# A change to a kernel

A Trainium2 kernel in Tile. Each change is traced through the code before it is run; then its result is given, and at the end why.

## The inputs

From the reference program:

~~~python
kernel_name = 'mk_flamingo_gated_d4_seqx_r8_1a2d3a'
~~~

The reference program's inputs, by name, type and shape:

~~~text
x: float32 [128, 64, 128]
ctx_768: float32 [128, 64, 96]
mask_BxS2_bk0: bool [128, 64]
mask_BxS2_bf1: bool [128, 64]
g_xattn: float32 [4]
g_ffn: float32 [4]
L0_xattn_W_q: float32 [128, 512]
L0_xattn_W_k: float32 [96, 512]
L0_xattn_W_v: float32 [96, 512]
L0_xattn_W_o: float32 [512, 128]
L0_xattn_b_o: float32 [128]
L0_ffn_sim_matrix: float32 [128, 16]
L0_ffn_gates: float32 [16]
L0_ffn_q_proj: float32 [16, 128, 64]
L0_ffn_k_proj: float32 [16, 128, 64]
L0_ffn_v_proj: float32 [16, 128, 64]
L0_ffn_o_proj: float32 [16, 64, 128]
L1_xattn_Wq: float32 [128, 512]
L1_xattn_Wk: float32 [96, 512]
L1_xattn_Wv: float32 [96, 512]
L1_xattn_Wo: float32 [512, 128]
L1_xattn_bo: float32 [128]
L1_ffn_w_freq_real: float32 [128, 128]
L1_ffn_w_freq_imag: float32 [128, 128]
L1_ffn_bias: float32 [128]
L2_xattn_Wq: float32 [128, 128]
L2_xattn_bq: float32 [128]
L2_xattn_Wk: float32 [96, 128]
L2_xattn_bk: float32 [128]
L2_xattn_Wv: float32 [96, 128]
L2_xattn_bv: float32 [128]
L2_xattn_Wo: float32 [128, 128]
L2_xattn_bo: float32 [128]
L2_ffn_gate_w: float32 [32, 128]
L2_ffn_gate_bias: float32 [32]
L2_ffn_expert_gate: float32 [32, 64, 128]
L2_ffn_expert_up: float32 [32, 64, 128]
L2_ffn_expert_down: float32 [32, 128, 64]
L2_ffn_shared_gate: float32 [128, 128]
L2_ffn_shared_up: float32 [128, 128]
L2_ffn_shared_down: float32 [128, 128]
L3_xattn_g_norm: float32 [128]
L3_xattn_null_kv: float32 [2, 64]
L3_xattn_Wq: float32 [128, 1024]
L3_xattn_Wkv: float32 [96, 2048]
L3_xattn_Wout: float32 [1024, 128]
L3_xattn_g_out: float32 [128]
L3_ffn_U1: float32 [128, 32]
L3_ffn_V1: float32 [32, 512]
L3_ffn_b1: float32 [512]
L3_ffn_U2: float32 [512, 32]
L3_ffn_V2: float32 [32, 128]
L3_ffn_b2: float32 [128]
~~~

## The kernel

This version passes the check below. Parts that the changes do not touch are left out, as marked.

~~~python
from contextlib import ExitStack
import numpy as np
import concourse.bass as bass
import concourse.tile as tile
from concourse import bass_utils, mybir
from concourse._compat import with_exitstack
F32 = mybir.dt.float32
U8 = mybir.dt.uint8
U32 = mybir.dt.uint32
AF = mybir.ActivationFunctionType
ALU = mybir.AluOpType
AX = mybir.AxisListType
P = 128
NB, SQ, DM = 128, 64, 128
DC = 96
NTOK = NB * SQ
NT = NTOK // P
NP = NT // 2
NG = NT // 4
FMAX = float(np.finfo(np.float32).max)
EPS = 1e-5
class Cols:
    def __init__(self, **widths):
        self.at, n = {}, 0
        for k, w in widths.items():
            self.at[k] = (n, n + w)
            n += w
        self.n = n
# ... lines 29 to 38 stand in the diff
    "cst": Cols(ident=128, ones=128, iota=16, tri=16, causal=128),
    "row": Cols(gx=4, gf=4, b0=128, b1=128, b1f=128, b2=128, b3f=128, gates=16, gb=32, nk=64, go=128),
}
@with_exitstack
def flamingo_kernel(ctx: ExitStack, tc: tile.TileContext, a: dict, out: bass.AP):
    nc = tc.nc
    vec, act, pool, pe = nc.vector, nc.scalar, nc.gpsimd, nc.tensor
    const = ctx.enter_context(tc.tile_pool(name="const", bufs=1))
    wpool = ctx.enter_context(tc.tile_pool(name="weights", bufs=1))
    psum = ctx.enter_context(tc.tile_pool(name="psum", bufs=1, space=bass.MemoryType.PSUM))
    def bank(name):
        return psum.tile([P, 512], F32, tag="one", name=name, bufs=4)
    def banks(name):
        return psum.tile([P, 2, 512], F32, tag="two", name=name, bufs=2)
    def views(t, key):
        return {k: t[:, lo:hi] for k, (lo, hi) in LAY[key].at.items()}
    def weights(key, queue=nc.sync):
        tag = "wx" if key.endswith("x") else "wf"
        t = wpool.tile([P, LAY[key].n], F32, tag=tag, name=f"w_{key}")
        queue.dma_start(out=t, in_=a[key])
        return views(t, key)
    def load(t, key, lo, hi, rows=slice(None)):
        nc.sync.dma_start(out=t, in_=a[key][rows, lo:hi])
    cst_t = const.tile([P, LAY["cst"].n], F32, name="cst_t")
    cst = views(cst_t, "cst")
    ident = cst["ident"]
# ... lines 65 to 67 left out
    ctxT = const.tile([DC + 1, NTOK], F32, name="ctxT")
    x_out = out.rearrange("b s c -> (b s) c").rearrange("(t p) c -> p t c", p=P)
    W = {}
# ... lines 71 to 91 left out
        for lo, hi in ((512, 1024), (1024, 2048)):
# ... lines 93 to 95 left out
        for lo, hi in ((2048, 4096), (4096, 8192)):
# ... lines 97 to 99 left out
    tg = const.tile([P, 8], F32, name="tg")
    act.activation(tg, row_t[:, 0:8], AF.Tanh)
    gbias = {}
    def gated_bias(key):
        if key not in gbias:
            n = dict(b0=0, b1=1, b1f=5, b2=2, b3f=7, go=3)[key]
            gbias[key] = const.tile([P, DM], F32, name=f"gbias_{key}")
            dve.tensor_scalar(gbias[key], row[key], tg[:, n:n + 1], None, ALU.mult)
        return gbias[key]
    nhalf = const.tile([P, 4], F32, name="nhalf")
    pool.memset(nhalf, -0.5)
    def bc(ap, axis, n):
        shape = list(ap.shape)
        shape.insert(axis, n)
        return ap.unsqueeze(axis).to_broadcast(shape)
# ... lines 115 to 128 left out
    dve, actor, gps, mat, sp = engines = [InOrder(e) for e in (vec, act, pool, pe, nc.sync)]
    def opened(name, bufs=1, side=None):
        pl = tc.tile_pool(name=name, bufs=bufs, side=side, reuse_waits="tile")
        return pl
    RIGHT = "right"
# ... lines 134 to 136 left out
        def step(self):
            if self.front:
                self.front = next(self.gen)
# ... lines 140 to 143 left out
        def __init__(self, engines, wk, late, w, off, p, name, qs, ks, mask=None, null=None, vrows=DC):
# ... lines 145 to 148 left out
        def new(self, tag, shape, bufs=1):
            return self.home.get(tag, self.wk).tile(shape, F32, tag=tag, name=f"{tag}_{self.name}", bufs=bufs)
# ... lines 151 to 205 left out
        def power(self):
            s16 = self.s.rearrange("p a r k -> p (a r) k")
            self.act.activation(s16, s16, AF.Exp)
        def divide(self):
            s16 = self.s.rearrange("p a r k -> p (a r) k")
            den, rec = self.new("den", [P, 16]), self.new("rec", [P, 16])
            self.dve.tensor_reduce(den, s16, AX.X, ALU.add)
            self.dve.reciprocal(rec, den)
            self.at = self.s if self.null is None else self.new("at", [P, 8, 2, 64])
            self.pool.tensor_tensor(self.at.rearrange("p a r k -> p (a r) k"), s16[:, :, 0:64], bc(rec, 2, 64), ALU.mult)
        def turn(self):
            self.aT = self.new("aT", [P, 2, 4, P])
            for t in range(2):
                ps = bank(f"psa_{self.name}_{t}")
                for j in range(4):
                    self.pe.transpose(ps[:, j * P:(j + 1) * P], self.at[:, t * 4 + j].rearrange("p r k -> p (r k)"), ident)
                self.act.copy(self.aT[:, t].rearrange("p j q -> p (j q)"), ps)
# ... lines 223 to 247 left out
        def new(self, tag, shape, bufs=1):
            return self.wk.tile(shape, F32, tag=tag, name=f"{tag}_{self.name}", bufs=bufs)
# ... lines 250 to 292 left out
    def cross(key, gate, bias, masked, nxt, ahead, start, mixed=False):
        yield False
        w = W[key]
        with opened(f"{key}_3") as late, opened(f"{key}_2") as wk, opened(f"{key}_1") as one:
# ... lines 297 to 302 left out
            N = [Norm(engines, wk, f"{key}_{p}") for p in range(NP)]
            xp = [x[:, 2 * p:2 * p + 2, :] for p in range(NP)]
            def norm(p, N=N, bias=bias, tag="ln_xn"):
                N[p].scaled(xp[p], tag)
                gps.tensor_tensor(xp[p], xp[p], bc(gated_bias(bias), 1, 2), ALU.add)
            def add(p):
                ps = bank(f"pso_{key}_{p}")
                H[p].project(ps)
                add_pair(p, ps, gate)
# ... lines 312 to 356 left out
    def l0_ffn(ahead):
        w = W["l0f"]
        XS = 5
        with opened("l0f_0", side=RIGHT) as fr:
# ... lines 361 to 366 left out
            dve.tensor_tensor(sq, w["sim"], w["sim"], ALU.mult)
# ... lines 368 to 377 left out
            dve.tensor_tensor(simn[:, 0:16], w["sim"], sr, ALU.mult)
            yield True
            st = [{} for _ in range(NG)]
            def small(g, tag, shape, dt=F32, bufs=1):
                st[g][tag] = wk.tile(shape, dt, tag=tag, name=f"{tag}_l0f_{g}", bufs=bufs)
                return st[g][tag]
# ... lines 384 to 386 left out
            def big(g, tag, bufs=1):
                st[g][tag] = homes[tag in FRONT].tile([P, 512], F32, tag=HOME.get(tag, tag), name=f"{tag}_l0f_{g}", bufs=bufs)
                return st[g][tag]
# ... lines 390 to 406 left out
            def norm(g):
                t0 = 4 * g
                xn = big(g, "xn").rearrange("p (t c) -> p t c", c=P)
                for t in range(4):
                    actor.activation(xn[:, t, :], x[:, t0 + t, :], AF.Identity, bias=st[g]["nb"][:, t:t + 1],
                                   scale=st[g]["rr"][:, t:t + 1])
            def transposes(g):
                xn = st[g]["xn"].rearrange("p (t c) -> p t c", c=P)
                ps = bank(f"psx_l0f_{g}")
                for t in range(4):
                    mat.transpose(ps[:, t * P:(t + 1) * P], xn[:, t, :], ident)
                actor.copy(big(g, "xT", 3), ps)
# ... lines 419 to 426 left out
            def router(g):
# ... lines 428 to 437 left out
                m8, ix = small(g, "m8", [P, 4, 8]), small(g, "ix", [P, 4, 8], U32)
# ... lines 439 to 457 left out
            def spread(g):
# ... lines 459 to 465 left out
            def fetch(g):
                wv = st[g]["wd"].rearrange("(j r) q -> r j q", r=2)
# ... lines 468 to 484 left out
            with opened("l0f_2") as wk2, opened("l0f_wb") as wbp:
# ... lines 486 to 488 left out
                def weigh(g, c, flip):
                    xs = wk2.tile([P, 2, 512], F32, tag="xs", name=f"xs_l0f_{g}_{c}_{flip}", bufs=XS)
                    dve.tensor_tensor(xs, st[g][f"wb{c}{flip}"], bc(st[g]["xT"], 1, 2), ALU.mult)
                    st[g][f"xs{c}{flip}"] = xs
                def qkv(g, c):
# ... lines 494 to 496 left out
                    xs = [[st[g][f"xs{c}{flip}"][:, i, :] for flip in range(2)] for i in range(2)]
# ... lines 498 to 502 left out
                    for i in range(2):
                        j = 2 * c + i
                        for flip in range(2):
                            mat.matmul(acc[flip * 64:(flip + 1) * 64, 1, :], lhsT=w[("va", "vb")[flip]][:, j * 64:(j + 1) * 64],
                                       rhs=xs[i][flip], start=j == 0, stop=j == 7)
                def leave(g):
                    acc = st[g]["qkv"]
                    actor.activation(big(g, "qT")[0:64, :], acc[0:64, 0, :], AF.Copy, scale=0.125)
                    actor.copy(big(g, "kT")[0:64, :], acc[64:128, 0, :])
                    actor.copy(big(g, "vT"), acc[:, 1, :])
                def scores(g):
                    S = st[g]
                    ps = S["pss"] = bank(f"pss_l0f_{g}")
                    for t in range(4):
                        cols = slice(t * P, (t + 1) * P)
# ... lines 518 to 526 stand in the diff
                    m, den = small(g, "m", [P, 4]), small(g, "den", [P, 4])
                    dve.tensor_reduce(m, s, AX.X, ALU.max)
                    dve.tensor_scalar(m, m, -1.0, None, ALU.mult)
                    at = big(g, "at")
                    for t in range(4):
                        actor.activation(at[:, t * P:(t + 1) * P], s[:, t, :], AF.Exp, bias=m[:, t:t + 1], accum_out=den[:, t:t + 1])
                def divide(g):
                    S = st[g]
                    rec = small(g, "rec", [P, 4])
                    dve.reciprocal(rec, S["den"])
                    for t in range(4):
                        cols = slice(t * P, (t + 1) * P)
                        actor.activation(S["at"][:, cols], S["at"][:, cols], AF.Copy, scale=rec[:, t:t + 1])
                def turn(g):
                    S = st[g]
                    ps = bank(f"psa_l0f_{g}")
                    for t in range(4):
                        mat.transpose(ps[:, t * P:(t + 1) * P], S["at"][:, t * P:(t + 1) * P], ident)
                    actor.copy(big(g, "aT"), ps)
                def heads(g):
                    S = st[g]
# ... lines 548 to 554 stand in the diff
                    dve.tensor_tensor(mix, st[g][f"wb{c}0"], bc(st[g]["oT"], 1, 2), ALU.mult)
                    st[g][f"mix{c}"] = mix
                def experts(g, c):
                    if c == 0:
                        st[g]["yo"] = bank(f"psy_l0f_{g}")
                    for i in range(2):
                        j = 2 * c + i
                        mat.matmul(st[g]["yo"], lhsT=w["o"][:, j * P:(j + 1) * P], rhs=st[g][f"mix{c}"][:, i, :],
                                  start=j == 0, stop=j == 7)
                def rows(g):
                    actor.copy(big(g, "ys"), st[g]["yo"])
                def back(g):
                    ys = st[g]["ys"]
                    ps = st[g]["psback"] = bank(f"psback_l0f_{g}")
                    for t in range(4):
                        mat.transpose(ps[:, t * P:(t + 1) * P], ys[:, t * P:(t + 1) * P], ident)
                def add(g):
                    xs = x[:, 4 * g:4 * g + 4, :].rearrange("p t c -> p (t c)")
                    dve.scalar_tensor_tensor(xs, st[g]["psback"], tg[:, 4:5], xs, ALU.mult, ALU.add)
                    st[g].clear()
                PLAN = [
# ... lines 576 to 579 left out
                    (0, qkv, 3), (-1, mixed, 0), (-1, mixed, 1), (0, leave), (-1, experts, 0), (-1, mixed, 2),
                    (-1, experts, 1), (-1, mixed, 3), (-1, experts, 2), (1, weigh, 0, 0), (1, weigh, 0, 1),
                    (-1, experts, 3), (-1, rows), (3, statistics), (3, norm),
                ]
                fetch(0)
                weigh(0, 0, 0)
                weigh(0, 0, 1)
                for i in range(NG + 2):
                    for n, (lag, f, *more) in enumerate(PLAN):
                        if 0 <= i + lag < NG:
                            f(i + lag, *more)
                        if i == n == 0:
                            router(1)
                            spread(1)
                            fetch(1)
                    if i == 1:
# ... lines 596 to 795 stand in the diff
        BIG = 3.0e38
        ahead().step()
        with opened("l2f_0", 2, RIGHT) as fr:
            homes = {True: fr}
            MAIN = ("ys",)
            st = [{} for _ in range(NG)]
            def new(g, tag, shape, dt=F32, bufs=2):
                st[g][tag] = homes[tag not in MAIN].tile(shape, dt, tag=tag, name=f"{tag}_l2f_{g}", bufs=bufs)
                return st[g][tag]
            def statistics(g):
                sts, mv = new(g, "sts", [P, 4, 6]), new(g, "mv", [P, 4, 2])
                for t in range(4):
                    dve.bn_stats(sts[:, t, :], x[:, 4 * g + t, :])
                for t in range(4):
                    dve.bn_aggr(mv[:, t, :], sts[:, t, :])
                rs, rr = new(g, "rs", [P, 4]), new(g, "rr", [P, 4])
                gps.tensor_scalar(rs, mv[:, :, 1], EPS, None, ALU.add)
                gps.tensor_tensor(rr, rs, nhalf, ALU.pow)
            def norm(g):
                xn = new(g, "xn", [P, 4, P], bufs=1)
                for t in range(4):
                    dve.tensor_scalar(xn[:, t, :], x[:, 4 * g + t, :], st[g]["mv"][:, t, 0:1], st[g]["rr"][:, t:t + 1],
                                      ALU.subtract, ALU.mult)
            def transposes(g):
                ps = bank(f"psx_l2f_{g}")
                for t in range(4):
                    mat.transpose(ps[:, t * P:(t + 1) * P], st[g]["xn"][:, t, :], ident)
                actor.copy(new(g, "xT", [P, 512]), ps)
            def logits(g):
                ps = st[g]["psl"] = bank(f"psl_l2f_{g}")
                for t in range(4):
                    mat.matmul(ps[32 * t:32 * t + 32, 0:P], lhsT=w["gw"], rhs=st[g]["xT"][:, t * P:(t + 1) * P],
                               start=True, stop=True)
                actor.copy(new(g, "lgT", [P, P], bufs=1), ps[:, 0:P])
            def sigmoid(g):
                mat.transpose(st[g]["psl"][:, P:2 * P], st[g]["lgT"], ident)
# ... lines 832 to 838 stand in the diff
                    dve.max(m8[:, i, :], c8[:, i, :])
# ... lines 840 to 846 stand in the diff
                dve.tensor_tensor(eq.rearrange("p t a b -> p t (a b)"), eq.rearrange("p t a b -> p t (a b)"),
                                  bc(cst["tri"], 1, 4), ALU.mult)
                dve.tensor_tensor(gt.rearrange("p t a b -> p (t a b)"), gt.rearrange("p t a b -> p (t a b)"),
                                  eq.rearrange("p t a b -> p (t a b)"), ALU.add)
                dve.tensor_reduce(rank, gt.rearrange("p t a b -> p (t a) b"), AX.X, ALU.add)
                dve.tensor_scalar(gm, rank, 2.0, None, ALU.is_lt)
            def best_experts(g):
                mk, b8, rp = st[g]["mk"], new(g, "b8", [P, 4, 8]), new(g, "rp", [P, 4, 32])
                dve.copy_predicated(mk.rearrange("p t (g e) -> p (t g) e", e=8), bc(st[g]["gm"], 2, 8),
                                    st[g]["ch"].rearrange("p t (g e) -> p (t g) e", e=8))
                for t in range(4):
                    dve.max(b8[:, t, :], mk[:, t, :])
# ... lines 859 to 863 left out
                dve.tensor_tensor(wt, rp, st[g]["sc"], ALU.mult)
# ... lines 865 to 869 left out
            def spread(g):
# ... lines 871 to 877 left out
            def fetch(g):
                wv = st[g]["wd"].rearrange("(j r) q -> r j q", r=2)
# ... lines 880 to 884 left out
            def hidden(g, j):
                xT = st[g]["xT"]
# ... lines 887 to 906 left out
            def leave(g):
                actor.copy(new(g, "ys", [P, 512]), st[g]["yo"])
            def rows(g):
# ... lines 910 to 912 left out
            def add(g):
                xs = x[:, 4 * g:4 * g + 4, :].rearrange("p t c -> p (t c)")
                dve.scalar_tensor_tensor(xs, st[g]["psback"], tg[:, 6:7], xs, ALU.mult, ALU.add)
                st[g].clear()
            PLAN = {
# ... lines 918 to 945 left out
    def l3_cross(ahead):
        w = W["l3x"]
        rs = (64 ** -0.5) ** 0.5
        one = ctx.enter_context(opened("l3x_0", side=RIGHT))
# ... lines 950 to 962 left out
        ps = bank("psnv")
# ... lines 964 to 970 left out
        N = [Norm(engines, one, f"l3x_{p}") for p in range(NP)]
# ... lines 972 to 1028 left out
    def l3_ffn(ahead):
        w = {}
        with opened("l3f_0", 2, RIGHT) as wk, ExitStack() as stack:
# ... lines 1032 to 1041 left out
                rs, rr = (wk.tile([P, 4], F32, tag=k, name=f"{k}_{nm}") for k in ("rs", "rr"))
# ... lines 1043 to 1048 left out
                xn = st[i]["xn", c] = wk.tile([P, 4, P], F32, tag="xn", name=f"xn_l3f_{g}")
# ... lines 1050 to 1054 left out
            def transposes(i, c):
                ps = bank(f"psx_l3f_{4 * i + c}")
                for t in range(4):
                    mat.transpose(ps[:, t * P:(t + 1) * P], st[i]["xn", c][:, t, :], ident)
                xT = st[i]["xT", c] = wk.tile([P, 512], F32, tag="xT", name=f"xT_l3f_{4 * i + c}", bufs=4)
                actor.copy(xT, ps)
# ... lines 1061 to 1084 left out
            def leave(i):
                st[i]["qT"] = wk2.tile([P, 512], F32, tag="qT", name=f"qT_l3f_{i}")
                actor.copy(st[i]["qT"], st[i]["psq"])
            def out_(i):
                for k in range(2):
                    pss = {c: bank(f"psy_l3f_{i}_{c}") for c in (2 * k, 2 * k + 1)}
                    for t in range(4):
                        cols = slice(t * P, (t + 1) * P)
                        for c in pss:
                            rows = slice(32 * c, 32 * c + 32)
                            mat.matmul(pss[c][:, cols], lhsT=st[i]["qT"][rows, cols], rhs=w["v2"][rows, :],
                                       start=True, stop=True)
                    for c in pss:
                        t0 = 16 * i + 4 * c
                        xs = x[:, t0:t0 + 4, :].rearrange("p t c -> p (t c)")
                        dve.scalar_tensor_tensor(xs, pss[c], tg[:, 7:8], xs, ALU.mult, ALU.add)
                        nc.sync.dma_start(out=x_out[:, t0:t0 + 4, :], in_=x[:, t0:t0 + 4, :])
            for n in range(-7, NG + 2):
                if n == -1:
                    w.update(W["l3f"])
                    wk2 = stack.enter_context(opened("l3f_2", 2))
# ... lines 1106 to 1123 left out
    def ahead(n):
        return lambda: layers[n + 1]
# ... lines 1126 to 1140 left out
    for k, (lo, hi) in LAY[key].at.items():
        m = _rows(np.asarray(parts[k], np.float32).reshape(-1, hi - lo))
        got.append(m)
    return np.ascontiguousarray(np.concatenate(got, axis=1))
# ... lines 1145 to 1148 left out
def _layout(i):
    f = {}
    f["x"] = i["x"].reshape(NT, P, DM).transpose(1, 0, 2).reshape(P, NT * DM)
    f["ctxT"] = np.concatenate([i["ctx_768"].reshape(NTOK, DC).T, np.ones((1, NTOK), np.float32)])
    for name, key in (("m0", "mask_BxS2_bk0"), ("m1", "mask_BxS2_bf1")):
        f[name] = i[key].reshape(NT, 2, SQ).transpose(1, 0, 2).reshape(2, NT * SQ)
    f["l0x"] = _pack("l0x", q=i["L0_xattn_W_q"], k=i["L0_xattn_W_k"], v=_v_cols(i["L0_xattn_W_v"]),
                     o=_o_rows(i["L0_xattn_W_o"]))
    f["l1x"] = _pack("l1x", q=i["L1_xattn_Wq"], k=i["L1_xattn_Wk"], v=_v_cols(i["L1_xattn_Wv"]),
                     o=_o_rows(i["L1_xattn_Wo"]))
    def halves(m, flip):
        m = m.reshape(8, 2, P, -1)
        a = np.concatenate([m[:, flip, :64], m[:, 1 - flip, 64:]], axis=1)
        return a.transpose(1, 0, 2).reshape(P, -1)
    qk = np.concatenate([i["L0_ffn_q_proj"], i["L0_ffn_k_proj"]], axis=2)
# ... lines 1164 to 1178 stand in the diff
                     sg=i["L2_ffn_shared_gate"].T, su=i["L2_ffn_shared_up"].T, sd=i["L2_ffn_shared_down"].T)
    wkv, wo = i["L3_xattn_Wkv"], i["L3_xattn_Wout"]
    nk, nv = i["L3_xattn_null_kv"]
    f["l3x"] = _pack("l3x", q=i["L3_xattn_Wq"], k=wkv[:, :1024],
                     v=np.concatenate([np.concatenate([_v_cols(wkv[:, c:c + 512]) for c in (1024, 1536)], axis=1),
                                       np.tile(nv, 16)[None]]),
                     o=np.concatenate([_o_rows(wo[c:c + 512]) for c in (0, 512)], axis=1),
                     gn=i["L3_xattn_g_norm"][:, None], nv=np.concatenate([nv, nv])[:, None])
    f["l3f"] = _pack("l3f", u1=i["L3_ffn_U1"], v1=np.tile(i["L3_ffn_V1"], (4, 1)),
                     u2=i["L3_ffn_U2"].reshape(4, P, 32).transpose(1, 0, 2).reshape(P, -1),
                     v2=np.tile(i["L3_ffn_V2"], (4, 1)), b1=i["L3_ffn_b1"].reshape(4, P).T)
    f["cst"] = _pack("cst", ident=np.eye(P), ones=np.ones((P, P)), iota=np.tile(np.arange(16), (P, 1)),
                     tri=np.tile(np.tril(np.ones((4, 4)), -1).reshape(1, 16), (P, 1)),
                     causal=np.kron(np.eye(2), np.tril(np.ones((SQ, SQ)))))
    vecs = dict(gx=i["g_xattn"], gf=i["g_ffn"], b0=i["L0_xattn_b_o"], b1=i["L1_xattn_bo"], b1f=i["L1_ffn_bias"],
                b2=i["L2_xattn_bo"], b3f=i["L3_ffn_b2"], gates=i["L0_ffn_gates"], gb=i["L2_ffn_gate_bias"],
# ... lines 1195 to 1209 left out
~~~

## The check

Each version is built for the chip and then run in the instruction-level simulator with its race detector on. The run must end, and the outputs must be finite and agree with the reference within bounds. A version can fail by a data race, a semaphore race, a deadlock, NaN or inf, wrong values, a read of memory that it has not written, or a refusal by the build. The simulator fills memory that was never written with NaN and refuses most reads of bytes that still belong to an earlier tile. Tile gives a tile its slot at its first write; tiles of one tag take their slots in the order in which the code first writes them, while other ready work may be reordered; a deadlock over slots is found when the kernel is built.

## Change 1, to the kernel above

~~~diff
--- before.py
+++ after.py
@@ -29,10 +29,10 @@
 XA = dict(q=512, k=512, v=512, o=512)
 LAY = {
     "l0x": Cols(**XA),
-    "l0f": Cols(qa=8 * 128, qb=8 * 128, va=8 * 64, vb=8 * 64, o=8 * 128, sim=16, st=128),
+    "l0f": Cols(qa=8 * 128, qb=8 * 128, va=8 * 64, vb=8 * 64, o=8 * 128, sim=16, st=64),
     "l1x": Cols(**XA),
     "l1f": Cols(re=128, im=128, dc=128, ds=128, dn=128),
-    "l2x": Cols(q=128, k=128, v=128, o=128, bq=1, bd=4),
+    "l2x": Cols(q=128, k=128, v=128, o=128, bq=1, bd=4, hot=62, ex=128, own=4),
     "l2f": Cols(gw=32, g=2048, u=2048, d=2048, sg=128, su=128, sd=128),
     "l3x": Cols(q=1024, k=1024, v=1024, o=1024, gn=1, nv=1),
     "l3f": Cols(u1=32, v1=512, u2=128, v2=128, b1=4),
@@ -518,9 +518,9 @@
                         mat.matmul(ps[:, cols], lhsT=S["qT"][0:64, cols], rhs=S["kT"][0:64, cols], start=True, stop=True)
                     ps = bank(f"psvd_l0f_{g}")
                     for t in range(4):
-                        cols = slice(t * P, (t + 1) * P)
-                        mat.matmul(ps[:, cols], lhsT=S["vT"][:, cols], rhs=w["st"], start=True, stop=True)
-                    actor.copy(big(g, "vd"), ps)
+                        mat.matmul(ps[:, t * 64:(t + 1) * 64], lhsT=S["vT"][:, t * P:(t + 1) * P], rhs=w["st"],
+                                   start=True, stop=True)
+                    actor.copy(big(g, "vd")[:, 0:256], ps[:, 0:256])
                 def softmax(g):
                     S = st[g]
                     dve.copy_predicated(s, bc(causal, 1, 4), S["pss"].rearrange("p (t k) -> p t k", k=P))
@@ -548,7 +548,9 @@
                     ps = bank(f"pso_l0f_{g}")
                     for t in range(4):
                         cols = slice(t * P, (t + 1) * P)
-                        mat.matmul(ps[:, cols], lhsT=S["vd"][:, cols], rhs=S["aT"][:, cols], start=True, stop=True)
+                        for half in range(2):
+                            mat.matmul(ps[half * 64:(half + 1) * 64, cols], lhsT=S["vd"][:, t * 64:(t + 1) * 64],
+                                       rhs=S["aT"][:, cols], start=True, stop=True)
                     actor.copy(big(g, "oT"), ps)
                 def mixed(g, c):
                     mix = wk2.tile([P, 2, 512], F32, tag="xs", name=f"mix_l0f_{g}_{c}", bufs=XS)
@@ -596,200 +598,216 @@
                         W["l1x"] = weights("l1x", sp)
     def l2_cross(ahead):
         stack = ExitStack()
-        with opened("l2x_0", 2, RIGHT) as wk:
-            w_t = wk.tile([P, LAY["l2x"].n], F32, name="w_l2x", bufs=1)
-            load(w_t, "l2x", 0, LAY["l2x"].n)
-            w = views(w_t, "l2x")
-            bqs = wk.tile([P, 1], F32, name="bqs", bufs=1)
-            dve.tensor_scalar(bqs, w["bq"], 8 ** -0.5, None, ALU.mult)
-            v = wk.tile([P, 4, 4, 2, 32], F32, name="vz", bufs=1)
-            gps.memset(v, 0.0)
-            hot = wk.tile([P, 2, 32], F32, name="hot_v", bufs=1)
-            gps.memset(hot, 0.0)
+        keep = ctx.enter_context(opened("l2x_v", 1, RIGHT))
+        early, late = ExitStack(), ExitStack()
+        wk = early.enter_context(opened("l2x_0", 2, RIGHT))
+        w_t = keep.tile([P, LAY["l2x"].n], F32, name="w_l2x")
+        load(w_t, "l2x", 0, LAY["l2x"].n)
+        w = views(w_t, "l2x")
+        bqs = wk.tile([P, 1], F32, name="bqs", bufs=1)
+        dve.tensor_scalar(bqs, w["bq"], 8 ** -0.5, None, ALU.mult)
+        v = keep.tile([P, 4, 4, 2, 32], F32, name="vz")
+        gps.memset(v, 0.0)
+        hot = [w["hot"][:, 30 - 2 * a:62 - 2 * a] for a in range(8)]
+        wv = w["v"].rearrange("p (c r d) -> p r c d", r=2, d=8)
+        yield True
+        cm = wk.tile([DC + 1, NB], F32, name="cm", bufs=1)
+        for c in range(4):
+            b0 = slice(c * NB // 4, (c + 1) * NB // 4)
+            dve.tensor_reduce(cm[:, b0], ctxT[:, c * NTOK // 4:(c + 1) * NTOK // 4].rearrange("p (b k) -> p b k", k=SQ),
+                              AX.X, ALU.add)
+            yield True
+        dve.tensor_scalar(cm, cm, 1.0 / SQ, None, ALU.mult)
+        ps = bank("psvm")
+        mat.matmul(ps[:, 0:NB], lhsT=w["v"][0:DC + 1, :], rhs=cm, start=True, stop=True)
+        vmT = keep.tile([P, NB], F32, name="vmT")
+        actor.copy(vmT, ps[:, 0:NB])
+        yield True
+        sg, su = [{} for _ in range(NG)], [{} for _ in range(NP)]
+        def small(g, tag, shape):
+            sg[g][tag] = wk.tile(shape, F32, tag=tag, name=f"{tag}_l2x_{g}")
+            return sg[g][tag]
+        def statistics(g):
+            sts, mv = small(g, "sts", [P, 4, 6]), small(g, "mv", [P, 4, 2])
+            for t in range(4):
+                dve.bn_stats(sts[:, t, :], x[:, 4 * g + t, :])
+            for t in range(4):
+                dve.bn_aggr(mv[:, t, :], sts[:, t, :])
+            rs, rr, nb = small(g, "rs", [P, 4]), small(g, "rr", [P, 4]), small(g, "nb", [P, 4])
+            gps.tensor_scalar(rs, mv[:, :, 1], EPS, None, ALU.add)
+            gps.tensor_tensor(rr, rs, nhalf, ALU.pow)
+            gps.tensor_tensor(nb, mv[:, :, 0], rr, ALU.mult)
+            gps.tensor_scalar(nb, nb, -1.0, None, ALU.mult)
+        def norm(g):
+            xn = sg[g]["xn"] = wk.tile([P, 4, P], F32, tag="xn", name=f"xn_l2x_{g}", bufs=1)
+            for t in range(4):
+                actor.activation(xn[:, t, :], x[:, 4 * g + t, :], AF.Identity, bias=sg[g]["nb"][:, t:t + 1],
+                                 scale=sg[g]["rr"][:, t:t + 1])
+            xs = x[:, 4 * g:4 * g + 4, :]
+            gps.tensor_tensor(xs, xs, bc(gated_bias("b2"), 1, 4), ALU.add)
+        def transposes(g):
+            ps = bank(f"psx_l2x_{g}")
+            for t in range(4):
+                mat.transpose(ps[:, t * P:(t + 1) * P], sg[g]["xn"][:, t, :], ident)
+            xT = sg[g]["xT"] = wk.tile([P, 512], F32, tag="xT", name=f"xT_l2x_{g}", bufs=1)
+            actor.copy(xT, ps)
+        def qk(g):
+            ps = bank(f"psq_l2x_{g}")
+            mat.matmul(ps, lhsT=w["q"], rhs=sg[g]["xT"], start=True, stop=True)
+            qT = sg[g]["q"] = wk.tile([P, 512], F32, tag="qT", name=f"qT_l2x_{g}")
+            actor.activation(qT, ps, AF.Identity, bias=bqs, scale=8 ** -0.5)
+            ps = bank(f"psk_l2x_{g}")
+            mat.matmul(ps, lhsT=w["k"][0:DC + 1, :], rhs=ctxT[:, g * 512:(g + 1) * 512], start=True, stop=True)
+            kT = sg[g]["k"] = wk.tile([P, 512], F32, tag="kT", name=f"kT_l2x_{g}")
+            actor.copy(kT, ps)
+        def spread(u):
+            for t in range(2):
+                q0 = (u % 2) * 256 + t * P
+                kb = su[u]["kb", t] = wk.tile([P, 2, 4, SQ], F32, tag="kb", name=f"kb_l2x_{u}_{t}")
+                gps.tensor_tensor(kb, bc(sg[u // 2]["k"][:, q0:q0 + P].rearrange("p (b k) -> p b k", k=SQ), 2, 4),
+                                  bc(bc(w["bd"], 1, 2), 3, SQ), ALU.mult)
+        def scores(u):
+            su[u]["sc"] = sc = [banks(f"sc_l2x_{u}_{i}") for i in range(2)]
+            for t in range(2):
+                q0 = (u % 2) * 256 + t * P
+                for b in range(2):
+                    for c in range(4):
+                        rows = slice(32 * c, 32 * c + 32)
+                        mat.matmul(sc[c // 2][b * 64:(b + 1) * 64, c % 2, t * 256:(t + 1) * 256],
+                                   lhsT=sg[u // 2]["q"][rows, q0 + b * SQ:q0 + (b + 1) * SQ],
+                                   rhs=su[u]["kb", t][rows, b].rearrange("p h k -> p (h k)"), start=True, stop=True)
+        def count(u, i):
+            actor.activation(junk, su[u]["sc"][i].rearrange("p c k -> p (c k)"), AF.Exp,
+                             accum_out=cnt[:, 2 * u + i:2 * u + i + 1])
+        def clamp(u, i):
+            if "s" not in su[u]:
+                su[u]["s"] = wk2.tile([P, 2, 16, SQ], F32, tag="s", name=f"s_l2x_{u}", bufs=3)
+            dve.tensor_scalar(
+                su[u]["s"][:, :, 8 * i:8 * i + 8, :].rearrange("p t (c h) k -> p c t (h k)", h=4),
+                su[u]["sc"][i].rearrange("p c (t k) -> p c t k", t=2), 10000.0, -10000.0, ALU.min, ALU.max)
+        def largest(u):
+            su[u]["m"] = wk2.tile([P, 32], F32, tag="m", name=f"m_l2x_{u}")
+            dve.tensor_reduce(su[u]["m"], su[u]["s"].rearrange("p t h k -> p (t h) k"), AX.X, ALU.max)
+        def less(u, t):
+            s = su[u]["s"]
+            gps.tensor_tensor(s[:, t], s[:, t], bc(su[u]["m"][:, 16 * t:16 * t + 16], 2, SQ), ALU.subtract)
+        def power(u, t):
+            s = su[u]["s"][:, t].rearrange("p h k -> p (h k)")
+            actor.activation(s, s, AF.Exp)
+        def values(u):
+            ps = bank(f"psv_l2x_{u}")
+            for b in range(4):
+                b0 = u * 256 + b * SQ
+                for r in range(2):
+                    mat.matmul(ps[r * 64:(r + 1) * 64, b * 64:(b + 1) * 64], lhsT=ctxT[:, b0:b0 + SQ],
+                               rhs=wv[0:DC + 1, r], start=True, stop=True)
+            su[u]["psv"] = ps
+        def place(u):
+            ps = su[u]["psv"]
             for r in range(2):
+                rows = slice(r * 64, r * 64 + 64)
+                flat = v[rows].rearrange("p b c j m -> p (b c j m)")
                 for j in range(2):
-                    gps.memset(hot[r * 64:(r + 1) * 64, j, 16 * j + 8 * r:16 * j + 8 * r + 8], 1.0)
-            wv = w["v"].rearrange("p (c r d) -> p r c d", r=2, d=8)
-            yield True
-            cm = wk.tile([DC + 1, NB], F32, name="cm", bufs=1)
-            for c in range(4):
-                b0 = slice(c * NB // 4, (c + 1) * NB // 4)
-                dve.tensor_reduce(cm[:, b0], ctxT[:, c * NTOK // 4:(c + 1) * NTOK // 4].rearrange("p (b k) -> p b k", k=SQ),
-                                  AX.X, ALU.add)
-                yield True
-            dve.tensor_scalar(cm, cm, 1.0 / SQ, None, ALU.mult)
-            ps = bank("psvm")
-            mat.matmul(ps[:, 0:NB], lhsT=w["v"][0:DC + 1, :], rhs=cm, start=True, stop=True)
-            vmT0 = wk.tile([P, NB], F32, name="vmT0", bufs=1)
-            actor.copy(vmT0, ps[:, 0:NB])
-            yield True
-            sg, su = [{} for _ in range(NG)], [{} for _ in range(NP)]
-            def small(g, tag, shape):
-                sg[g][tag] = wk.tile(shape, F32, tag=tag, name=f"{tag}_l2x_{g}")
-                return sg[g][tag]
-            def statistics(g):
-                sts, mv = small(g, "sts", [P, 4, 6]), small(g, "mv", [P, 4, 2])
-                for t in range(4):
-                    dve.bn_stats(sts[:, t, :], x[:, 4 * g + t, :])
-                for t in range(4):
-                    dve.bn_aggr(mv[:, t, :], sts[:, t, :])
-                rs, rr, nb = small(g, "rs", [P, 4]), small(g, "rr", [P, 4]), small(g, "nb", [P, 4])
-                gps.tensor_scalar(rs, mv[:, :, 1], EPS, None, ALU.add)
-                gps.tensor_tensor(rr, rs, nhalf, ALU.pow)
-                gps.tensor_tensor(nb, mv[:, :, 0], rr, ALU.mult)
-                gps.tensor_scalar(nb, nb, -1.0, None, ALU.mult)
-            def norm(g):
-                xn = sg[g]["xn"] = wk.tile([P, 4, P], F32, tag="xn", name=f"xn_l2x_{g}", bufs=1)
-                for t in range(4):
-                    actor.activation(xn[:, t, :], x[:, 4 * g + t, :], AF.Identity, bias=sg[g]["nb"][:, t:t + 1],
-                                     scale=sg[g]["rr"][:, t:t + 1])
-                xs = x[:, 4 * g:4 * g + 4, :]
-                gps.tensor_tensor(xs, xs, bc(gated_bias("b2"), 1, 4), ALU.add)
-            def transposes(g):
-                ps = bank(f"psx_l2x_{g}")
-                for t in range(4):
-                    mat.transpose(ps[:, t * P:(t + 1) * P], sg[g]["xn"][:, t, :], ident)
-                xT = sg[g]["xT"] = wk.tile([P, 512], F32, tag="xT", name=f"xT_l2x_{g}", bufs=1)
-                actor.copy(xT, ps)
-            def qk(g):
-                ps = bank(f"psq_l2x_{g}")
-                mat.matmul(ps, lhsT=w["q"], rhs=sg[g]["xT"], start=True, stop=True)
-                qT = sg[g]["q"] = wk.tile([P, 512], F32, tag="qT", name=f"qT_l2x_{g}")
-                actor.activation(qT, ps, AF.Identity, bias=bqs, scale=8 ** -0.5)
-                ps = bank(f"psk_l2x_{g}")
-                mat.matmul(ps, lhsT=w["k"][0:DC + 1, :], rhs=ctxT[:, g * 512:(g + 1) * 512], start=True, stop=True)
-                kT = sg[g]["k"] = wk.tile([P, 512], F32, tag="kT", name=f"kT_l2x_{g}")
-                actor.copy(kT, ps)
-            def spread(u):
-                for t in range(2):
-                    q0 = (u % 2) * 256 + t * P
-                    kb = su[u]["kb", t] = wk.tile([P, 2, 4, SQ], F32, tag="kb", name=f"kb_l2x_{u}_{t}")
-                    gps.tensor_tensor(kb, bc(sg[u // 2]["k"][:, q0:q0 + P].rearrange("p (b k) -> p b k", k=SQ), 2, 4),
-                                      bc(bc(w["bd"], 1, 2), 3, SQ), ALU.mult)
-            def scores(u):
-                su[u]["sc"] = sc = [banks(f"sc_l2x_{u}_{i}") for i in range(2)]
-                for t in range(2):
-                    q0 = (u % 2) * 256 + t * P
-                    for b in range(2):
+                    o0 = 48 * j + 8 * r
+                    dve.tensor_copy(flat.rearrange("p (n m) -> p n m", m=64)[:, :, o0:o0 + 8],
+                                    ps[rows, 0:256].rearrange("p (n j d) -> p n j d", j=2, d=8)[:, :, j, :])
+        def turn(u, t):
+            aT = su[u]["aT", t] = wk2.tile([P, 8, P], F32, tag="aT", name=f"aT_l2x_{u}_{t}")
+            for i in range(2):
+                ps = bank(f"psa_l2x_{u}_{t}_{i}")
+                for j in range(4):
+                    h = 2 * (4 * i + j)
+                    mat.transpose(ps[:, j * P:(j + 1) * P],
+                                  su[u]["s"][:, t, h:h + 2, :].rearrange("p h k -> p (h k)"), ident)
+                copy = dve.tensor_copy if t == i == 0 else actor.copy
+                copy(aT[:, 4 * i:4 * i + 4, :].rearrange("p j q -> p (j q)"), ps)
+        def heads(u):
+            ps = su[u]["o"] = bank(f"pso_l2x_{u}")
+            for t in range(2):
+                for b in range(2):
+                    for j in range(2):
                         for c in range(4):
-                            rows = slice(32 * c, 32 * c + 32)
-                            mat.matmul(sc[c // 2][b * 64:(b + 1) * 64, c % 2, t * 256:(t + 1) * 256],
-                                       lhsT=sg[u // 2]["q"][rows, q0 + b * SQ:q0 + (b + 1) * SQ],
-                                       rhs=su[u]["kb", t][rows, b].rearrange("p h k -> p (h k)"), start=True, stop=True)
-            def count(u, i):
-                actor.activation(junk, su[u]["sc"][i].rearrange("p c k -> p (c k)"), AF.Exp,
-                                 accum_out=cnt[:, 2 * u + i:2 * u + i + 1])
-            def clamp(u, i):
-                if "s" not in su[u]:
-                    su[u]["s"] = wk2.tile([P, 2, 16, SQ], F32, tag="s", name=f"s_l2x_{u}", bufs=3)
-                dve.tensor_scalar(
-                    su[u]["s"][:, :, 8 * i:8 * i + 8, :].rearrange("p t (c h) k -> p c t (h k)", h=4),
-                    su[u]["sc"][i].rearrange("p c (t k) -> p c t k", t=2), 10000.0, -10000.0, ALU.min, ALU.max)
-            def largest(u):
-                su[u]["m"] = wk2.tile([P, 32], F32, tag="m", name=f"m_l2x_{u}")
-                dve.tensor_reduce(su[u]["m"], su[u]["s"].rearrange("p t h k -> p (t h) k"), AX.X, ALU.max)
-            def less(u, t):
-                s = su[u]["s"]
-                gps.tensor_tensor(s[:, t], s[:, t], bc(su[u]["m"][:, 16 * t:16 * t + 16], 2, SQ), ALU.subtract)
-            def power(u, t):
-                s = su[u]["s"][:, t].rearrange("p h k -> p (h k)")
-                actor.activation(s, s, AF.Exp)
-            def values(u):
-                ps = bank(f"psv_l2x_{u}")
-                for b in range(4):
-                    b0 = u * 256 + b * SQ
-                    for r in range(2):
-                        mat.matmul(ps[r * 64:(r + 1) * 64, b * 64:(b + 1) * 64], lhsT=ctxT[:, b0:b0 + SQ],
-                                   rhs=wv[0:DC + 1, r], start=True, stop=True)
-                su[u]["psv"] = ps
-            def place(u):
-                ps = su[u]["psv"]
-                for r in range(2):
-                    rows = slice(r * 64, r * 64 + 64)
-                    flat = v[rows].rearrange("p b c j m -> p (b c j m)")
-                    for j in range(2):
-                        o0 = 48 * j + 8 * r
-                        dve.tensor_copy(flat.rearrange("p (n m) -> p n m", m=64)[:, :, o0:o0 + 8],
-                                        ps[rows, 0:256].rearrange("p (n j d) -> p n j d", j=2, d=8)[:, :, j, :])
-            def turn(u, t):
-                aT = su[u]["aT", t] = wk2.tile([P, 8, P], F32, tag="aT", name=f"aT_l2x_{u}_{t}")
-                for i in range(2):
-                    ps = bank(f"psa_l2x_{u}_{t}_{i}")
-                    for j in range(4):
-                        h = 2 * (4 * i + j)
-                        mat.transpose(ps[:, j * P:(j + 1) * P],
-                                      su[u]["s"][:, t, h:h + 2, :].rearrange("p h k -> p (h k)"), ident)
-                    actor.copy(aT[:, 4 * i:4 * i + 4, :].rearrange("p j q -> p (j q)"), ps)
-            def heads(u):
-                ps = su[u]["o"] = bank(f"pso_l2x_{u}")
+                            mat.matmul(ps[32 * c:32 * c + 32, t * P + b * 64:t * P + b * 64 + 64],
+                                       lhsT=v[:, 2 * t + b, c, j, :],
+                                       rhs=su[u]["aT", t][:, 2 * c + j, b * 64:(b + 1) * 64],
+                                       start=j == 0, stop=j == 1)
+            for a in range(8):
                 for t in range(2):
                     for b in range(2):
-                        for j in range(2):
-                            for c in range(4):
-                                mat.matmul(ps[32 * c:32 * c + 32, t * P + b * 64:t * P + b * 64 + 64],
-                                           lhsT=v[:, 2 * t + b, c, j, :],
-                                           rhs=su[u]["aT", t][:, 2 * c + j, b * 64:(b + 1) * 64],
-                                           start=j == 0, stop=j == 1)
-                for t in range(2):
-                    for j in range(2):
-                        for c in range(4):
-                            mat.matmul(ps[32 * c:32 * c + 32, 256 + t * P:256 + (t + 1) * P],
-                                       lhsT=hot[:, j, :], rhs=su[u]["aT", t][:, 2 * c + j, :], start=j == 0, stop=j == 1)
-            def divide(u):
-                rec = wk2.tile([P, 256], F32, tag="rec", name=f"rec_l2x_{u}", bufs=1)
-                dve.reciprocal(rec, su[u]["o"][:, 256:512])
-                dve.tensor_tensor(oT[:, u * 256:(u + 1) * 256], su[u]["o"][:, 0:256], rec, ALU.mult)
-                su[u].clear()
-            PLAN = [
-                ("u", 0, count, 0), ("u", 0, clamp, 1), ("u", 0, clamp, 0), ("u", 0, count, 1),
-                ("u", -3, heads), ("g", 3, qk), ("u", -1, power, 0), ("u", -1, power, 1),
-                ("u", -2, values), ("u", -2, turn, 0), ("u", 1, scores), ("u", -2, turn, 1), ("g", 4, transposes),
-                ("u", 0, largest), ("u", 0, less, 0), ("u", 0, less, 1), ("u", -2, place), ("u", 2, spread),
-                ("u", -3, divide), ("g", 6, statistics), ("g", 5, norm),
-            ]
-            def period(i):
-                for kind, lag, f, *more in PLAN:
-                    n = i + lag
-                    if 0 <= n < NP and (kind == "u" or n % 2 == 0):
-                        f(n if kind == "u" else n // 2, *more)
-            for i in range(-6, -1):
-                period(i)
-                yield i < -2
-            one = stack.enter_context(opened("l2x_1"))
-            W["l3x"] = weights("l3x")
-            oT = one.tile([P, NTOK], F32, name="oT_all")
-            cnt = one.tile([P, NT], F32, name="cnt")
-            vmT = one.tile([P, NB], F32, name="vmT")
-            actor.copy(vmT, vmT0)
-            wo = one.tile([P, P], F32, name="wo_l2x")
-            actor.copy(wo, w["o"])
-            with opened("l2x_2", 2, RIGHT) as wk2:
-                junk = wk2.tile([P, 1024], mybir.dt.bfloat16, name="junk", bufs=1)
-                for i in range(-1, NP + 3):
-                    period(i)
-        good = one.tile([P, NT], F32, name="good")
-        dve.tensor_tensor(good, cnt, cnt, ALU.is_equal)
-        tot = one.tile([P, 1], F32, name="tot")
-        dve.tensor_reduce(tot, good, AX.X, ALU.add)
-        ps = bank("psnan")
-        mat.matmul(ps[:, 0:1], lhsT=cst["ones"], rhs=tot, start=True, stop=True)
-        bad = one.tile([P, 1], U8, name="bad")
-        dve.tensor_scalar(bad, ps[:, 0:1], float(P * NT), None, ALU.is_lt)
-        psf = {}
-        for n in range(NG // 2 + 1):
-            if n < NG // 2:
-                og = oT[:, n * 1024:(n + 1) * 1024]
-                dve.copy_predicated(og.rearrange("p (b q) -> p b q", q=SQ), bc(bad.to_broadcast([P, 16]), 2, SQ),
-                                    bc(vmT[:, 16 * n:16 * n + 16], 2, SQ))
-                psf[n] = banks(f"psf_{n}")
-                for t in range(8):
-                    mat.matmul(psf[n][:, t // 4, t % 4 * P:(t % 4 + 1) * P], lhsT=og[:, t * P:(t + 1) * P], rhs=wo,
-                               start=True, stop=True)
-            if n >= 1:
-                xs = x[:, 8 * n - 8:8 * n, :].rearrange("p t c -> p (t c)")
-                dve.scalar_tensor_tensor(xs, psf.pop(n - 1).rearrange("p k c -> p (k c)"), tg[:, 2:3], xs, ALU.mult, ALU.add)
-                ahead().step()
-                ahead().step()
+                        c0 = 64 * t + 32 * b
+                        mat.matmul(ps[c0:c0 + 32, 256:320], lhsT=hot[a],
+                                   rhs=su[u]["aT", t][:, a, b * 64:(b + 1) * 64], start=a == 0, stop=a == 7)
+        def invert(u):
+            rec = wk2.tile([P, SQ], F32, tag="rec", name=f"rec_l2x_{u}", bufs=1)
+            dve.reciprocal(rec, su[u]["o"][:, 256:320])
+            own = su[u]["own"] = wk2.tile([P, 4, SQ], F32, tag="own", name=f"own_l2x_{u}", bufs=1)
+            gps.tensor_tensor(own, bc(rec, 1, 4), bc(w["own"], 2, SQ), ALU.mult)
+        def expand(u):
+            mat.matmul(su[u]["o"][:, 256:512], lhsT=w["ex"], rhs=su[u]["own"].rearrange("p a q -> p (a q)"),
+                       start=True, stop=True)
+        def divide(u):
+            cols = slice(u * 256, (u + 1) * 256)
+            actor.copy(oT[:, cols], su[u]["o"][:, 256:512])
+            dve.tensor_tensor(oT[:, cols], su[u]["o"][:, 0:256], oT[:, cols], ALU.mult)
+            su[u].clear()
+        PLAN = [
+            ("u", 0, count, 0), ("u", 0, clamp, 1), ("u", 0, clamp, 0), ("u", 0, count, 1),
+            ("u", -3, heads), ("u", -3, invert), ("g", 3, qk), ("u", -1, power, 0), ("u", -1, power, 1),
+            ("u", -2, values), ("u", -2, turn, 0), ("u", 1, scores), ("u", -2, turn, 1), ("u", -3, expand), ("g", 4, transposes),
+            ("u", 0, largest), ("u", 0, less, 0), ("u", 0, less, 1), ("u", -2, place), ("u", 2, spread),
+            ("u", -3, divide), ("g", 6, statistics), ("g", 5, norm),
+        ]
+        def period(i):
+            for kind, lag, f, *more in PLAN:
+                n = i + lag
+                if 0 <= n < NP and (kind == "u" or n % 2 == 0):
+                    f(n if kind == "u" else n // 2, *more)
+        for i in range(-6, -1):
+            period(i)
+            yield i < -2
+        one = stack.enter_context(opened("l2x_1"))
+        W["l3x"] = weights("l3x")
+        oT = one.tile([P, NTOK], F32, name="oT_all")
+        cnt = one.tile([P, NT], F32, name="cnt")
+        wk2 = late.enter_context(opened("l2x_2", 2))
+        junk = wk2.tile([P, 1024], mybir.dt.bfloat16, name="junk", bufs=1)
+        for i in range(-1, NP):
+            period(i)
+        early.close()
+        bad, psf = one.tile([P, 1], U8, name="bad"), {}
+        def check():
+            good, tot = one.tile([P, NT], F32, name="good"), one.tile([P, 1], F32, name="tot")
+            dve.tensor_tensor(good, cnt, cnt, ALU.is_equal)
+            dve.tensor_reduce(tot, good, AX.X, ALU.add)
+            ps = bank("psnan")
+            mat.matmul(ps[:, 0:1], lhsT=cst["ones"], rhs=tot, start=True, stop=True)
+            dve.tensor_scalar(bad, ps[:, 0:1], float(P * NT), None, ALU.is_lt)
+        def leave(g):
+            og = oT[:, g * 512:(g + 1) * 512]
+            dve.copy_predicated(og.rearrange("p (b q) -> p b q", q=SQ), bc(bad.to_broadcast([P, 8]), 2, SQ),
+                                bc(vmT[:, 8 * g:8 * g + 8], 2, SQ))
+            psf[g] = bank(f"psf_{g}")
+            for t in range(4):
+                cols = slice(t * P, (t + 1) * P)
+                mat.matmul(psf[g][:, cols], lhsT=og[:, cols], rhs=w["o"], start=True, stop=True)
+        def add(g):
+            xs = x[:, 4 * g:4 * g + 4, :].rearrange("p t c -> p (t c)")
+            dve.scalar_tensor_tensor(xs, psf.pop(g), tg[:, 2:3], xs, ALU.mult, ALU.add)
+        def groups(lo, hi):
+            for g in range(lo, hi + 2):
+                if g < hi:
+                    leave(g)
+                if g >= lo + 2:
+                    add(g - 2)
+                    ahead().step()
+        check()
+        period(NP)
+        groups(0, 5)
+        period(NP + 1)
+        groups(5, 10)
+        period(NP + 2)
+        groups(10, NG)
+        late.close()
         stack.close()
     def l2_ffn(ahead):
         w = W["l2f"]
@@ -832,7 +850,7 @@
                 actor.activation(new(g, "sc", [P, 4, 32]).rearrange("p t e -> p (t e)"), st[g]["psl"][:, P:2 * P], AF.Sigmoid)
                 gps.memset(new(g, "mk", [P, 4, 32]), 0.0)
             def groups(g):
-                ch, m8, gs = new(g, "ch", [P, 4, 32]), new(g, "m8", [P, 16, 8]), new(g, "gs", [P, 4, 4])
+                ch, m8, gs = new(g, "ch", [P, 4, 32]), new(g, "m8", [P, 16, 8], bufs=1), new(g, "gs", [P, 4, 4])
                 dve.tensor_tensor(ch, st[g]["sc"], bc(row["gb"], 1, 4), ALU.add)
                 c8 = ch.rearrange("p t (g e) -> p (t g) e", e=8)
                 for i in range(16):
@@ -840,7 +858,8 @@
                 dve.tensor_tensor(gs.rearrange("p t g -> p (t g)"), m8[:, :, 0], m8[:, :, 1], ALU.add)
             def best_groups(g):
                 gs = st[g]["gs"]
-                gt, eq, rank = new(g, "gt", [P, 4, 4, 4]), new(g, "eq", [P, 4, 4, 4]), new(g, "rank", [P, 16])
+                gt, eq = (new(g, k, [P, 4, 4, 4], bufs=1) for k in ("gt", "eq"))
+                rank = new(g, "rank", [P, 16])
                 gm = new(g, "gm", [P, 16], U8)
                 dve.tensor_tensor(gt, bc(gs, 2, 4), bc(gs, 3, 4), ALU.is_gt)
                 dve.tensor_tensor(eq, bc(gs, 2, 4), bc(gs, 3, 4), ALU.is_equal)
@@ -1164,15 +1183,21 @@
     f["l0f"] = _pack("l0f", qa=halves(qk, 0), qb=halves(qk, 1),
                      va=halves(i["L0_ffn_v_proj"], 0), vb=halves(i["L0_ffn_v_proj"], 1),
                      o=i["L0_ffn_o_proj"].reshape(8, P, P).transpose(1, 0, 2).reshape(P, -1),
-                     sim=i["L0_ffn_sim_matrix"], st=np.tile(np.eye(64), (2, 2)))
+                     sim=i["L0_ffn_sim_matrix"], st=np.tile(np.eye(64), (2, 1)))
     n = np.arange(P)
     ang = 2 * np.pi * (np.outer(n, n) % P) / P
     f["l1f"] = _pack("l1f", re=i["L1_ffn_w_freq_real"], im=i["L1_ffn_w_freq_imag"],
                      dc=np.cos(ang), ds=np.sin(ang), dn=-np.cos(ang))
+    ones, heads = np.zeros((2, 64, 62)), np.zeros((32, P))
+    for r in range(2):
+        ones[r, :, [30 + r, 46 + r]] = 1
+    for h in range(16):
+        heads[h, 8 * h:8 * h + 8] = 1
     f["l2x"] = _pack("l2x", q=i["L2_xattn_Wq"],
                      k=np.concatenate([i["L2_xattn_Wk"], i["L2_xattn_bk"][None]]),
                      v=np.concatenate([i["L2_xattn_Wv"], i["L2_xattn_bv"][None]]), o=i["L2_xattn_Wo"],
-                     bq=i["L2_xattn_bq"][:, None], bd=np.tile(np.repeat(np.eye(4), 8, axis=0), (4, 1)))
+                     bq=i["L2_xattn_bq"][:, None], bd=np.tile(np.repeat(np.eye(4), 8, axis=0), (4, 1)),
+                     hot=ones.reshape(P, 62), ex=np.tile(heads, (4, 1)), own=np.repeat(np.eye(4), 32, axis=0))
     f["l2f"] = _pack("l2f", gw=i["L2_ffn_gate_w"].T,
                      g=i["L2_ffn_expert_gate"].reshape(2048, P).T, u=i["L2_ffn_expert_up"].reshape(2048, P).T,
                      d=i["L2_ffn_expert_down"].transpose(0, 2, 1).reshape(16, P, P).transpose(1, 0, 2).reshape(P, -1),
~~~

### Trace

1. The hunks, in order.
 - `LAY`: `st` goes from 128 to 64 columns. `l2x` gains `hot=62, ex=128, own=4`, so 711 columns.
 - l0f scores: `psvd` and `vd` use columns 0:256.
 - l0f heads: two M=64 matmuls per `t`.
 - l2_cross pools: a lasting right pool `l2x_v` holds `w_l2x`, `vz` and `vmT`. `l2x_0` closes through `early`. `l2x_2` moves to the left side.
 - l2_cross body: denominators go to `o[:, 256:320]`, with new `invert` and `expand`. One `turn` copy moves to DVE. The tail is interleaved as `check` and `groups`.
 - l2f: `m8`, `gt`, `eq` get `bufs=1`.
 - `_layout`: new `st`, `hot`, `ex`, `own`.

2. l0f `st`. `np.tile(np.eye(64), (2, 1))` is [128, 64], which suits the width 64. The matmul `ps[:, t * 64:(t + 1) * 64]` gives token rows and v[d]+v[d+64]. For t=3 the columns are 192:256, so `ps[:, 0:256]` is fully written before the copy. Are columns 256:512 of `vd` read anywhere printed? `heads` reads `S["vd"][:, t * 64:(t + 1) * 64]`, at most 256. Closed by that line.

3. l0f heads. Each half writes 64 partitions from 0 or 64, M=64, N=128. Old `st` duplicated the 64 columns; the two halves now duplicate the rows. Every matmul is a complete group (`start=True, stop=True`). The Trainium skill's PSUM page says a first_mm clears bits and not data over bank × written quadrants, so other columns keep their values. All 128 rows of `oT` are written.

4. Packing `hot`. `ones[r, :, [30 + r, 46 + r]] = 1` sets two columns for all 64 k, and the reshape puts row r*64+k. Slice `a` is columns 30-2a to 62-2a: a=0 is 30:62, a=3 is 24:56, a=7 is 16:48. The ones fall at local columns 2a+r and 2a+16+r. For a=7, r=1 these are 15 and 31, inside 32. Rows 16..31 repeat the sums, so the reciprocal meets no empty row.

5. Denominator matmuls. `turn` fills `aT[:, 4 * i + j]` from heads h=2(4i+j), so index a holds heads 2a, 2a+1 on rows (r k). The target is `ps[c0:c0 + 32, 256:320]`, c0=64t+32b: 0, 32, 64, 96. Four groups are open at once in one bank; do their starts clear one another? Each sits in its own quadrant, and a start clears only quadrants written. The numerator groups on columns 0:256 finished earlier in PE order; losing their bits leaves their data. The eight terms accumulate properly.

6. `invert`. `rec` is [P, 64] from all 128 written partitions. `own[p, a, q]` equals rec[p, q] where p//32 == a, else zero, since `np.repeat(np.eye(4), 32, axis=0)` is [128, 4]. Could rec be inf and make 0*inf? Scores are finite after clamp and the maximum is subtracted, so each sum is at least 1. GpSimd operands are `rec`, `w["own"]`, `own`: all SBUF, hence legal.

7. `expand`. K=128, M=128, N=256. Output row p, column 64a+q takes rec[32a + p//8, q], as `heads[h, 8 * h:8 * h + 8] = 1` for h<16 and rows 16..31 are zero. Numerator row 32c+16j+8r+d is head 4c+2j+r = p//8, and its column t*128+b*64+q has a=2t+b. The two layouts agree. The overwrite of 256:320 follows DVE's read: the `own` operand depends on `rec`. The start clears bits in a bank with nothing open.

8. `divide`. ACT copies 256:512 into `oT`, then DVE multiplies with one PSUM input and one SBUF input, and `oT` dependence orders them. `su[u].clear()` comes after `expand` in PLAN. The DVE copy in `turn` reads one PSUM tensor and writes SBUF.

9. PSUM slots of tag `one` (4) in a middle period, i=10. `pso` of u=7 lives from heads to divide. `psq`, `psk` pass through ACT. Then `psv` of u=8 lives to place, leaving two slots for the four `psa`, each freed by a copy. Before `psx`, the slots hold pso and psv. Does the in-order chain close a cycle? PE `expand(7)` needs `own(7)`, needing DVE reciprocal(7), needing PE `heads(7)`, earlier in PE order. DVE's first `psa` copy follows that reciprocal and needs only PE work before `expand`. GpSimd reaches `own` before `less(10)` and `spread(12)`. No edge runs backwards.

10. SBUF slots. `s` has 3: clamp(10) with turn(8) still pending makes 8, 9, 10, and 8 ends before clamp(11). `aT` has 2: both of u=8 are read by heads(8) before turn(9). `rec` and `own` with 1: each is consumed before the next `invert`. `vz` is rewritten in `place(8)` after `heads(7)` read it.

11. Pool nesting. Right: `l2x_v`, then `l2x_0`, closed by `early.close()` before `groups` steps `l2f_0` open. Left: `l2x_1`, then `l2x_2`, closed in reverse. Periods NP.. use only `wk2`, `keep`, `one`: u work at lags -1, -2, -3. Does a `g` item touch the closed `wk`? With i=32, `qk` has n=35, not below NP=32. Closed.

12. Tail order. All counts finish by period 31, before `check()` reads `cnt`. period(32) divides u=29, so groups 0..9 (u up to 19) are ready for `groups(0, 5)` and `groups(5, 10)`; `groups(10, NG)` follows divide(31). A group is 512 columns or 8 batches, matching `vmT[:, 8 * g:8 * g + 8]`. `groups` loops to hi+1, so each drains every `psf`; three live at most. With a possible `psl` retained by the l2f front, period 33 still has pso, psv, psl and one psa: four, no cycle.

13. Stepping l2_ffn ahead. Before: 2 steps per 2 groups, 8 times; now one per `add`, 16 in all. Step 1 now has only group 0 added where two were before. Does the front read x of group 1 there? The steps lie in lines 918 to 945, left out. A front needing group g no sooner than step g+1 is safe; nothing printed shows otherwise.

14. Space. In the l2x main phase: `w_l2x` +776, `hot` -256, second `vmT` -512, `wo` -512, `rec` -768, `own` +1024: -248 bytes. Ahead of it, +520. During the tail, `l2x_2` (24576+8192+2048+256+256+1024 = 36352) now coexists with `l2f_0`, but `l2x_0` (about 17252) is gone. The single-buffered l2f tiles give back 1024. `l2x_v` stays for 2844+4096+512 = 7452 bytes through l2f and l3. Those phases' tiles are partly left out, so no total can be formed.

15. l2f `bufs=1`. `m8` is last read in the printed lines by the `gs` sum, `gt` and `eq` by the `rank` reduction and its feeding add; the next group's first write just waits for these.

16. Weighing. No printed fault was found. The riskiest new access is `expand` over `o[:, 256:512]`, closed by `rhs=su[u]["own"]` and the matching layout of `ex`. What remains is the space for `l2x_v` in later layers and the earlier first step of l2f. The forecast is a pass.

Verdict before the run: it passes the check (chance of passing: 75 in 100).

### Result

The version passed the check. It also gave the right result on a Trainium2 chip.

## Why change 1 passed

A near version deadlocked:

~~~text
DeadlockException: Deadlock detected!
Tile w_l3f_24601 (needed by I-24602, InstDMACopy from kernel.py::58) is waiting for a slot of tag 'wf' of pool 'weights' (bufs=1); all of that tag's slots are held by w_l2f_8956.
Tile psa_l2x_31_0_0_19773 (needed by I-19774, InstMatmult from kernel.py::124) is waiting for a slot of tag 'one' of pool 'psum' (bufs=4); all of that tag's slots are held by psf_3_19669, psf_4_19681, pso_l2x_30_19694, psv_l2x_31_19763.
If the tiles on a line above must be live at the same time, raise bufs= for their tag or give some of them another tag.
  line 1231, in kernel: with tile.TileContext(nc) as tc:
~~~

From that version to this one:

~~~diff
--- before.py
+++ after.py
@@ -720,5 +720,5 @@
                     mat.transpose(ps[:, j * P:(j + 1) * P],
                                   su[u]["s"][:, t, h:h + 2, :].rearrange("p h k -> p (h k)"), ident)
-                copy = dve.tensor_copy if t == i == 1 else actor.copy
+                copy = dve.tensor_copy if t == i == 0 else actor.copy
                 copy(aT[:, 4 * i:4 * i + 4, :].rearrange("p j q -> p (j q)"), ps)
         def heads(u):
@@ -795,8 +795,8 @@
             dve.scalar_tensor_tensor(xs, psf.pop(g), tg[:, 2:3], xs, ALU.mult, ALU.add)
         def groups(lo, hi):
-            for g in range(lo, hi):
-                if g < NG:
+            for g in range(lo, hi + 2):
+                if g < hi:
                     leave(g)
-                if 0 <= g - 2 < NG:
+                if g >= lo + 2:
                     add(g - 2)
                     ahead().step()
@@ -807,5 +807,5 @@
         groups(5, 10)
         period(NP + 2)
-        groups(10, NG + 2)
+        groups(10, NG)
         late.close()
         stack.close()
~~~

The easiest place to break is the tail, where `groups` is interleaved with the last periods. All PSUM tiles of tag `one` share 4 slots. In `period(NP + 1)`, with NP = 32, `heads(30)` fills `pso` and `values(31)` fills `psv`. `turn(31, 0)` then needs a slot for `psa`. `pso` stays until `divide(30)` and `psv` until `place(31)`; both come later in PLAN.

Here `for g in range(lo, hi + 2)` with `if g < hi` makes `groups(0, 5)` leave groups 0 to 4 and also add all five. No `psf` therefore crosses into the period, and two slots remain for `psa` and anything the next layer holds.

The near version looped over `range(lo, hi)`. It left 0 to 4 but added only 0, 1 and 2; `add(3)` and `add(4)` waited for `groups(5, 10)`, after the period. Its message shows exactly this: `psa_l2x_31_0_0` waits while `psf_3`, `psf_4`, `pso_l2x_30` and `psv_l2x_31` hold all 4 slots. The rule, slots freed only by later work that stands, on engines that `InOrder` keeps in the code's order, behind work held up by the waiting tile, fits the message; the check's statement on tags gives only the order in which slots are taken.

The `w_l3f` line is likely a knock-on: `w_l2f` cannot be released while the l2x tail is stuck. The moved DVE copy in `turn` is not named by the message; that edit alone was not run.

The trace in hindsight. Step 12 decided it: "`groups` loops to hi+1, so each drains every `psf`; three live at most", then the slot count for period 33. The recount agrees: before `add(g - 2)` the live tiles are g, g-1 and g-2, and none remains when the period begins. Step 9 gives the same `pso`, `psv` and `psa` pressure for a middle period.

One detail of step 9 is false: at i=10 no `psq` or `psk` is made, because `("g", 3, qk)` gives n=13 and `period` runs a `g` item only for even n; `qk` runs in odd periods. The slot count of that step does not rest on it. The byte counts of step 14 recount correctly: -248, +520, 36352, 17252, 1024 and 7452.

The possible `psl` in step 12, the front's reads of `x` in step 13 and the space total in step 14 rested on left-out lines. The pass settles that the kernel fits and that the earlier front step is correct; it does not show whether `psl` was held then.

To carry over. When a pipelined tail is cut into pieces with other work between them, list which PSUM tiles each piece leaves unreleased at its end, and add them to what the interleaved work holds before its own first release, against the tag's `bufs`.
